# A change to a kernel

A Trainium2 kernel in Tile for eight cores. Each change is traced through the code before it is run; then its result is given, and at the end why.

## The inputs

From the reference program:

~~~python
kernel_name = 'mk_decoder_preln_d1_seqx_r4_8e9115'
~~~

The reference program's inputs, by name, type and shape, before any split over the cores:

~~~text
x: bfloat16 [2, 1024, 256]
ctx_1024: bfloat16 [2, 77, 256]
L0_attn_Wc_down: bfloat16 [256, 128]
L0_attn_Wq_up: bfloat16 [128, 256]
L0_attn_Wkv_up: bfloat16 [128, 32]
L0_attn_Wc_proj: bfloat16 [256, 256]
L0_xattn_W_qkv: bfloat16 [256, 768]
L0_xattn_b_qkv: bfloat16 [768]
L0_xattn_W_out: bfloat16 [256, 256]
L0_xattn_b_out: bfloat16 [256]
L0_ffn_gate_w: bfloat16 [14, 256]
L0_ffn_w1: bfloat16 [14, 256, 512]
L0_ffn_b1: bfloat16 [14, 512]
L0_ffn_w2: bfloat16 [14, 512, 256]
L0_ffn_b2: bfloat16 [14, 256]
~~~

## The kernel

This version passes the check below. Parts that the changes do not touch are left out, as marked.

~~~python
import numpy as np
import ml_dtypes
import concourse.bass as bass
from concourse import mybir
from concourse.dve_ops import TENSOR_ADD_SAT
BF = mybir.dt.bfloat16
F32 = mybir.dt.float32
U16 = mybir.dt.uint16
AF = mybir.ActivationFunctionType
OP = mybir.AluOpType
AX = mybir.AxisListType
I32 = mybir.dt.int32
F16 = mybir.dt.float16
ET = mybir.EngineType
BIG = 3.0e38
RZ_MIN, RZ_MAX = 1.0e-28, 1.0e28
WARM = 0.6
class Plan:
    HOP = {"pe": 0.2, "act": 0.15, "dve": 0.14, "pool": 0.14, "ext": 0.0}
    def __init__(self, free, slots):
        self.ops, self.wr, self.rd = [], {}, {}
        self.free, self.slots, self.floor = dict(free), slots, 0.0
    def ext(self, key, t):
        self.add("ext", 0.0, None, (), (key,), at=t)
    def add(self, eng, dur, fn, r, w, b=0.0, at=0.0, slots=True, nb=0.0):
        o = dict(wk=tuple(w), eng=eng, dur=dur, fn=fn, b=b, nb=nb, at=max(at, self.floor if eng != "ext" else 0.0), i=len(self.ops), pre={}, suc=[], ps=[])
        for k in list(r) + list(w):
            for q in self.wr.get(k, ()):
                o["pre"][q["i"]] = True
        for k in w:
            for q in self.rd.get(k, ()):
                o["pre"].setdefault(q["i"], False)
        for k in r:
            assert k in self.wr, k
# ... lines 35 to 44 left out
    def order(self):
# ... lines 46 to 50 left out
        for o in reversed(ops):
            o["path"] = o["dur"] + max([ops[i]["path"] + self.HOP[o["eng"]] for i in o["suc"]], default=0.0)
            o["b"] = max([ops[i]["b"] for i in o["suc"]] + [o["b"]])
            o["rank"] = o["path"] + o["b"] + o["nb"]
        npre = [len(o["pre"]) for o in ops]
        ready = [i for i in range(len(ops)) if npre[i] == 0]
# ... lines 57 to 111 left out
def input_shard_spec():
    return {"x": ("core_a", None, None), "ctx_1024": ("core_a", None, None)}
def kernel(tc, ins, outs):
# ... lines 115 to 128 left out
    ):
        def c(shape, dt, name):
            return cst.tile(shape, dt, name=name)
        SB_ = [po.tile([128, 1024], F32, name=f"S{i}") for i in range(2)]
        MB_ = [po.tile([128, 512], F32, name=f"M{i}") for i in range(2)]
        rot = {"s": 0, "m": 0}
        def smt():
            rot["s"] += 1
            return SB_[rot["s"] % 2]
        def misc():
            rot["m"] += 1
            return MB_[rot["m"] % 2]
        def w_(shape, dt, name):
            return wk.tile(shape, dt, name=name, tag=name)
        with tc.manual_schedule():
# ... lines 144 to 180 left out
            V = c([128, 8, 17], BF, "V")
# ... lines 182 to 186 left out
            PT = {}
# ... lines 188 to 217 left out
            nc.sync.dma_start(out=b1z[0:14, :], in_=ins["L0_ffn_b1"][:, :])
            nc.sync.dma_start(out=b2[0:14, :], in_=ins["L0_ffn_b2"][:, :])
            w1 = c([128, 14, 2, 512], BF, "w1")
            w2 = c([128, 14, 4, 256], BF, "w2")
# ... lines 222 to 233 left out
            KT = c([128, 8, 128], BF, "KT")
# ... lines 235 to 244 left out
            k2T = c([128, 2, 77], BF, "k2T")
            k2z = c([128, 2, 8, 77], BF, "k2z")
            gT = c([128, 2, 14], F32, "gT")
            gTb = c([128, 2, 2, 14], BF, "gTb")
            woT = c([128, 4, 128], BF, "woT")
            Wg = c([128, 2, 2, 14], BF, "Wg")
            gsum = c([128, 1], F32, "gsum")
            gmn = c([128, 1], F32, "gmn")
            gwc = c([128, 256], F32, "gwc")
            x2 = c([128, 2, 256], F32, "x2")
            x1b = c([128, 2, 256], F32, "x1b")
            hh = c([128, 2, 256], F32, "hh")
            hb = c([128, 2, 256], F32, "hb")
            xnb = c([128, 2, 256], BF, "xnb")
            rzs = c([128, 4, 16], F32, "rzs")
            OH = c([128, 2, 2, 14], BF, "OH")
            GT = c([128, 2, 2, 14], BF, "GT")
            fi = c([128, 2, 2], F32, "fi")
            wts = c([128, 2, 2], F32, "wts")
            mine = c([128, 2, 256], BF, "mine")
            O = [po.tile([128, 512], F32, name=f"O{t}") for t in range(2)]
            P = O[0][:, 384:440]
            pl = Plan({"act": 2.7, "pool": 2.6, "dve": 0.8, "pe": 0.4}, {"S:": 2, "M:": 2, "N:": 1})
            A = pl.add
            where = {}
            def bank(k):
                return {"S": SB_, "M": MB_, "N": O[1:]}[k[0]][where[k]]
            def bfv(k, n):
                return bank(k)[:].bitcast(BF)[:, 0:n * 128].rearrange("p (a b) -> p a b", b=128)
            def ev(eng, dst, src, r, w, n, b=0.0):
                if eng == "act":
                    A("act", n / 1200 + 0.051, lambda: nc.scalar.copy(dst, src()), r, w, b)
                else:
                    A("dve", n / 960 + 0.065, lambda: nc.vector.tensor_copy(dst, src()), r, w, b)
            def ix(i):
                return i if i < 2 else (i - 6 if i >= 8 else i + 2)
            for k, t in dict(ident=2.2, eps=0.5, ones=0.6, zer=0.8, gm8=1.75, vones=2.3, wcd=2.67, xt0=3.45, wqu=3.65, xo=4.05, wkvu=4.3,
                             xt4=5.1, cmask=4.8, ctxs=5.0, brow=6.0, gw=6.0, wqkv=8.3, wcp=8.5, bvb=8.7, wout=9.0,
                             bob=9.3).items():
                pl.ext(k, t)
            def f():
                for k in range(2):
                    nc.tensor.transpose(bfv("M:wt", 2)[:, k, :], wcd[:, k, :], ident[:])
            A("pe", 0.22, f, ["wcd", "ident"], ["M:wt"])
            A("act", 0.36, lambda: nc.scalar.activation(wcT[:], bank("M:wt")[:].bitcast(BF)[:, 0:256], AF.Copy, accum_out=wsum[:]),
              ["M:wt"], ["wcT", "wsum"])
            A("dve", 0.07, lambda: nc.vector.tensor_scalar(nmean[:], wsum[:], 1.0 / 256, None, op0=OP.mult), ["wsum"], ["nmean"])
            A("dve", 0.2, lambda: nc.vector.tensor_scalar(wcTc[:], wcT[:], nmean[:], None, op0=OP.subtract), ["wcT", "nmean"], ["wcTc"])
            def f():
                for k in range(2):
                    nc.tensor.matmul(bank("S:wq")[:, k * 512:k * 512 + 256], wcTc[:, k * 128:(k + 1) * 128], wqu[:], start=True, stop=True)
            A("pe", 0.43, f, ["wcTc", "wqu"], ["S:wq"])
            def f():
                for k in range(2):
                    nc.tensor.matmul(bank("S:wq")[:, 256 + k * 512:288 + k * 512], wcTc[:, k * 128:(k + 1) * 128], wkvu[:], start=True, stop=True)
            A("pe", 0.06, f, ["wcTc", "wkvu", "S:wq"], ["S:wk"] if False else ["wkps"])
            wqv = lambda: bank("S:wq")[:].rearrange("p (k f) -> p k f", k=2)
            ev("act", wqc[:], lambda: wqv()[:, :, 0:256], ["S:wq"], ["wqc"], 512)
            ev("dve", wkv[:], lambda: wqv()[:, :, 256:288], ["S:wq", "wkps"], ["wkv"], 64)
            def stats(i, key):
                src = xt[:, i, :] if i < 8 else xo[:, i - 8, :]
                A("dve", 0.335, lambda: nc.vector.bn_stats(stx[:, ix(i), :], src), [key], [f"st{i}"])
                A("dve", 0.075, lambda: nc.vector.bn_aggr(mvx[:, ix(i), :], stx[:, ix(i), :]), [f"st{i}"], [f"mv{i}"])
            def rstds(ids, b=0.0):
                lo, hi = min(map(ix, ids)), max(map(ix, ids)) + 1
                ks = [f"mv{i}" for i in ids]
                A("act", 0.19, lambda: nc.scalar.activation(lnx[:, lo:hi], mvx[:, lo:hi, 1], AF.Ln, bias=eps[:]), ks + ["eps"],
                  [f"ln{i}" for i in ids], b)
                A("act", 0.1, lambda: nc.scalar.activation(rsx[:, lo:hi], lnx[:, lo:hi], AF.Exp, scale=-0.5), [f"ln{i}" for i in ids],
                  [f"rs{i}" for i in ids], b)
            def ktrans(j0, n, xkey, eng, b=0.0, pk="M:"):
                for j in range(j0, j0 + n, 2):
                    def f(j=j):
                        for jj in range(2):
                            for k in range(2):
                                nc.tensor.transpose(bfv(f"{pk}x{j}", 4)[:, k * 2 + jj, :], xt[:, j + jj, k * 128:(k + 1) * 128], ident[:])
                    A("pe", 0.4 if j < 4 else 0.27, f, [xkey, "ident"], [f"{pk}x{j}"], b)
                    ev(eng, xT[:, :, j * 128:(j + 2) * 128], lambda j=j: bfv(f"{pk}x{j}", 4).rearrange("p (k a) b -> p k (a b)", k=2),
                       [f"{pk}x{j}"], [f"xT{j}"], 256 if eng == "dve" else 512, b)
            def kproj(j0, n, eng, b=0.0):
                def f():
                    for jj in range(n):
                        for k in range(2):
                            nc.tensor.matmul(bank(f"M:k{j0}")[:, jj * 32:jj * 32 + 32], xT[:, k, (j0 + jj) * 128:(j0 + jj + 1) * 128],
                                             wkv[:, k, :], start=(k == 0), stop=(k == 1))
                A("pe", 0.06 * n, f, [f"xT{j}" for j in range(j0, j0 + n, 2)] + ["wkv"], [f"M:k{j0}"], b)
                ps_ = lambda: bank(f"M:k{j0}")[:, 0:32 * n].rearrange("p (j d) -> p j d", j=n)
                if eng == "pool":
                    ev("dve", kv_[:, j0:j0 + n], ps_, [f"M:k{j0}"], [f"kv{j0}"], 32 * n, b)
                    src, key, e, d1, d2 = (lambda: kv_[:, j0:j0 + n]), f"kv{j0}", nc.gpsimd, 0.574, 0.15
                else:
                    src, key, e, d1, d2 = ps_, f"M:k{j0}", nc.vector, 0.26, 0.11
                for jj in range(n):
                    j = j0 + jj
                    A(eng, d1, lambda jj=jj, j=j: e.tensor_scalar(
                        Krep[:, j], src()[:, jj, 0:16].unsqueeze(1).to_broadcast([128, 8, 16]), rsx[:, ix(j):ix(j) + 1], None, op0=OP.mult),
                      [key, f"rs{j}"], [f"Kr{j}"], b)
                A(eng, d2, lambda: e.tensor_tensor(
                    V[:, j0:j0 + n, 0:16], src()[:, :, 16:32], rsx[:, ix(j0):ix(j0) + n].unsqueeze(2).to_broadcast([128, n, 16]), op=OP.mult),
                  [key, "vones"] + [f"rs{j}" for j in range(j0, j0 + n)], [f"V{j}" for j in range(j0, j0 + n)], b)
            def krept(j0, n, eng, b=0.0):
                def f():
                    for jj in range(n):
                        nc.tensor.transpose(bfv(f"M:t{j0}", n)[:, jj, :], Krep[:, j0 + jj].rearrange("p g d -> p (g d)"), ident[:])
                A("pe", 0.1 * n, f, [f"Kr{j}" for j in range(j0, j0 + n)] + ["ident"], [f"M:t{j0}"], b)
                ev(eng, KT[:, j0:j0 + n, :], lambda: bfv(f"M:t{j0}", n), [f"M:t{j0}"], [f"KT{j}" for j in range(j0, j0 + n)],
                   128 * n // (2 if eng == "dve" else 1), b)
# ... lines 352 to 354 left out
            def tr2(key, src, r, dst, w, eng, b=0.0):
                def f():
                    for k in range(2):
                        nc.tensor.transpose(bfv(key, 2)[:, k, :], src[:, k * 128:(k + 1) * 128], ident[:])
                A("pe", 0.15, f, r + ["ident"], [key], b)
                ev(eng, dst, lambda: bfv(key, 2), [key], w, 128 if eng == "dve" else 256, b)
# ... lines 361 to 363 left out
                def f():
                    for k in range(2):
                        nc.tensor.matmul(bank(f"{qk}q{t}")[:, 0:256], xoT[t][:, k, :], wqc[:, k, :], start=(k == 0), stop=(k == 1))
# ... lines 367 to 407 left out
            NK = ["N:xo0", "N:qt0", "N:xo1", "N:q1", "N:qt1"]
            def attn(t, bb):
                def A(eng, dur, fn, r, w, b=0.0, slots=True):
                    pl.add(eng, dur, fn, r, w, slots=slots, b=bb)
                A("pe", 0.15, lambda: nc.tensor.matmul(O[t][:, 0:272], zer[:, 0:128], zer[:, 0:272], start=True, stop=False,
                                                       skip_group_check=True), ["zer"], [f"O{t}"] + (NK if t else []), slots=False)
                for j in range(4 * t + 4):
                    d = j - 4 * t
                    lo = max(0, 32 * d)
                    w = 128 - lo
                    st = {128: 256, 96: 256, 64: 128, 32: 64}[w]
                    n = min(8, 1024 // st)
                    name = f"d{d}" if d >= 0 else "ab"[j % 2]
                    for g0 in range(0, 8, n):
                        sk = f"S:a{t}.{j}.{g0}"
                        pk = [f"PT{name}.{g}" for g in range(g0, g0 + n, 4)]
                        def f(j=j, lo=lo, w=w, st=st, n=n, g0=g0, sk=sk):
                            Sv = bank(sk)[:, 0:n * st].rearrange("p (g s) -> p g s", g=n)[:, :, 0:2 * w]
                            for q in range(n):
                                nc.tensor.matmul(Sv[:, q, :], KT[:, j, :], qz[t][:, g0 + q, :, lo:128], start=True, stop=True)
                        A("pe", n * 2 * w / 1950 + 0.02, f, [f"KT{j}"] + [f"qz{t}.{g}" for g in range(g0, g0 + n, 2)], [sk])
                        def f(j=j, lo=lo, w=w, st=st, n=n, g0=g0, sk=sk):
                            Sv = bank(sk)[:, 0:n * st].rearrange("p (g s) -> p g s", g=n)[:, :, 0:2 * w]
                            dst = PT[t, j][:].rearrange("p (c g) w -> p g c w", c=2)[:, g0:g0 + n, :, lo:128]
                            nc.scalar.activation(dst, Sv.rearrange("p g (c w) -> p g c w", c=2), AF.Exp)
                        A("act", n * 2 * w / 1200 + 0.051, f, [sk], pk)
                        if d >= 0:
                            def f(j=j, lo=lo, n=n, g0=g0):
                                strip = PT[t, j][:].rearrange("p (c g) w -> p g c w", c=2)[:, g0:g0 + n, :, lo:lo + 32]
                                nc.vector.tensor_tensor(
                                    strip, strip, cmask[:].unsqueeze(1).unsqueeze(1).to_broadcast([128, n, 2, 32]), op=OP.min)
                            A("dve", n * 32 / 960 + 0.065, f, pk + ["cmask"], pk)
                        def f(j=j, n=n, g0=g0):
                            for g in range(g0, g0 + n):
                                for h in (g, 8 + g):
                                    nc.tensor.matmul(O[t][:, h * 17:(h + 1) * 17], PT[t, j][:, h, :], V[:, j, :],
                                                     start=False, stop=(j == 4 * t + 3), skip_group_check=True)
                        A("pe", n * 2 * 0.026, f, pk + [f"V{j}"] + ([f"Pz{d}"] if d > 0 else []) + [f"O{t}"], [f"O{t}"])
            def xprep(A):
                def f():
                    mb = bank("M:cx")[:].bitcast(BF)
                    nc.tensor.transpose(mb[:, 0:128], brow[:], ident[:])
                    for k in range(2):
                        nc.tensor.transpose(mb[:, 128 + k * 128:128 + k * 128 + 77], ctxs[0:77, k * 128:(k + 1) * 128],
                                            ident[0:77, 0:77])
# ... lines 453 to 456 left out
                def f():
                    for cc in range(2):
                        for k in range(2):
                            nc.tensor.matmul(bank("M:xk")[:, cc * 77:(cc + 1) * 77], wqkv[:, k, 256 + cc * 128:256 + (cc + 1) * 128],
                                             ctxT[:, k, :], start=(k == 0), stop=(k == 1))
# ... lines 462 to 469 left out
                def f():
                    for k in range(2):
                        nc.tensor.matmul(bank("M:xv")[0:77, 0:256], ctxT[:, k, :], wqkv[:, k, 512:768], start=(k == 0), stop=(k == 1))
# ... lines 473 to 481 left out
                def f():
                    for k in range(2):
                        nc.tensor.transpose(bank("M:gt")[:, k * 128:(k + 1) * 128], gwc[:, k * 128:(k + 1) * 128], identf[:])
# ... lines 485 to 487 left out
                def f():
                    for kk in range(2):
                        for cc in range(2):
                            nc.tensor.transpose(bfv("M:wo", 4)[:, 2 * cc + kk, :], wout[:, kk, cc * 128:(cc + 1) * 128], ident[:])
# ... lines 492 to 495 left out
                def f():
                    for kk in range(2):
                        for n, (cc, a) in enumerate([(0, 0), (0, 1), (1, 0), (1, 1)]):
                            nc.tensor.matmul(bank("M:wg")[:, kk * 14:kk * 14 + 14], woT[:, 2 * cc + kk, :], gTb[:, a, cc, :],
                                             start=(n == 0), stop=(n == 3))
# ... lines 501 to 516 left out
            def chain(t, e1, b, A=A, bank=bank, exact=False):
                sk, qs = ("S:", 512) if t else ("M:", 128)
                def T_(name, shape, dt):
                    if (name, t) not in memo:
                        memo[name, t] = c(shape, dt, f"{name}_{t}")
                    return memo[name, t]
                def bfv(k, n):
                    return bank(k)[:].bitcast(BF)[:, 0:n * 128].rearrange("p (a b) -> p a b", b=128)
                def ev(eng, dst, src, r, w, n, b=0.0):
                    f = nc.scalar.copy if eng == "act" else nc.vector.tensor_copy
                    A(eng, n / 1200 + 0.051 if eng == "act" else n / 960 + 0.065, lambda: f(dst, src()), r, w, b)
                def tr2(key, src, r, dst, w, eng, b=0.0):
                    def f():
                        for k in range(2):
                            nc.tensor.transpose(bfv(key, 2)[:, k, :], src[:, k * 128:(k + 1) * 128], ident[:])
                    A("pe", 0.15, f, r + ["ident"], [key], b)
                    ev(eng, dst, lambda: bfv(key, 2), [key], w, 128 if eng == "dve" else 256, b)
                def k(name):
                    return f"{name}.{t}"
                def normalize(src, skey, idx, tag):
                    rz = rzs[:, idx, :]
                    y = T_("y" + tag, [128, 16, 16], BF)
                    v = lambda: src().rearrange("p (h d) -> p h d", h=16)
                    A("dve", 0.165, lambda: nc.vector.reciprocal(rz, v()[:, :, 16]), [skey], [k("rz" + tag)], b)
                    A("dve", 0.335, lambda: nc.vector.tensor_tensor(y[:], v()[:, :, 0:16], rz.unsqueeze(2).to_broadcast([128, 16, 16]),
                                                                    op=OP.mult), [skey, k("rz" + tag)], [k("y" + tag)], b)
                    yT = T_("yT" + tag, [128, 2, 128], BF)
                    tr2(k("M:yt" + tag), y[:].rearrange("p h d -> p (h d)"), [k("y" + tag)], yT[:], [k("yT" + tag)], e1, b)
                    return yT
                def bn2(src, r, tag):
                    st = T_("st" + tag, [128, 6], F32)
                    mv = T_("mv" + tag, [128, 2], F32)
                    rr = T_("rr" + tag, [128, 2], F32)
                    A("dve", 0.335, lambda: nc.vector.bn_stats(st[:], src()), r, [k("st" + tag)], b)
                    A("dve", 0.075, lambda: nc.vector.bn_aggr(mv[:], st[:]), [k("st" + tag)], [k("mv" + tag)], b)
                    A("act", 0.19, lambda: nc.scalar.activation(rr[:, 1:2], mv[:, 1:2], AF.Ln, bias=eps[:]), [k("mv" + tag)], [k("l" + tag)], b)
                    A("act", 0.1, lambda: nc.scalar.activation(rr[:, 0:1], rr[:, 1:2], AF.Exp, scale=-0.5), [k("l" + tag)], [k("r" + tag)], b)
                    return mv, rr
                yT = normalize(lambda: O[t][:, 0:272], f"O{t}", t, "a")
                def f():
                    for kk in range(2):
                        nc.tensor.matmul(bank(k(sk + "pr"))[:, 0:256], yT[:, kk, :], wcp[:, kk, :], start=False, stop=(kk == 1),
                                         skip_group_check=True)
# ... lines 560 to 571 left out
                def f():
                    for cc in range(2):
                        for kk in range(2):
                            nc.tensor.matmul(bank(k(sk + "q2"))[:, cc * qs:cc * qs + 128], wqkv[:, kk, cc * 128:(cc + 1) * 128],
                                             xT2[:, kk, :], start=(kk == 0), stop=(kk == 1))
# ... lines 577 to 607 left out
                        def f(xk=xk, cc=cc, q=q):
                            for g in range(4 * q, 4 * q + 4):
                                nc.tensor.matmul(bank(xk)[0:77, g * 128:(g + 1) * 128], k2z[:, cc, g, :], q2[:, cc, :],
                                                 start=True, stop=True)
# ... lines 612 to 617 left out
                        def f(cc=cc, q=q):
                            for h in range(8 * cc + 4 * q, 8 * cc + 4 * q + 4):
                                nc.tensor.matmul(O[t][:, h * 17:(h + 1) * 17], P2[0:77, h, :], V2[0:77, h, :], start=True, stop=True)
                        A("pe", 0.11, f, [k(f"P2{cc}{q}"), "V2"], [f"O{t}"], b)
                yT2 = normalize(lambda: O[t][:, 0:272], f"O{t}", 2 + t, "b")
                def f():
                    for kk in range(2):
                        nc.tensor.matmul(bank(k(sk + "ow"))[:, 0:256], yT2[:, kk, :], wout[:, kk, :], start=(kk == 0), stop=(kk == 1))
                A("pe", 0.27, f, [k("yTb"), "wout"], [k(sk + "ow")], b)
                A("dve", 0.335, lambda: nc.vector.tensor_tensor(x2[:, t], bank(k(sk + "ow"))[:, 0:256], x1b[:, t], op=OP.add),
                  [k(sk + "ow"), k("x1b")], [k("x2")], b)
                x1T = T_("x1T", [128, 256], F32)
                lg1 = T_("lg1", [128, 14], F32)
                lg = T_("lg", [128, 14], F32)
                def f():
                    for kk in range(2):
                        nc.tensor.transpose(bank(k("M:x1"))[:, kk * 128:(kk + 1) * 128], x1b[:, t, kk * 128:(kk + 1) * 128], identf[:])
                A("pe", 0.3, f, [k("x1b"), "identf"], [k("M:x1")], b)
                ev("dve", x1T[:], lambda: bank(k("M:x1"))[:, 0:256], [k("M:x1")], [k("x1T")], 256, b)
                def f():
                    for kk in range(2):
                        nc.tensor.matmul(bank(k("M:l1"))[:, 0:14], x1T[:, kk * 128:(kk + 1) * 128], gT[:, kk, :], start=(kk == 0), stop=(kk == 1))
                A("pe", 0.15, f, [k("x1T"), "gT"], [k("M:l1")], b)
                A("dve", 0.08, lambda: nc.vector.tensor_copy(lg1[:], bank(k("M:l1"))[:, 0:14]), [k("M:l1")], [k("lg1")], b)
                def f():
                    for kk in range(2):
                        for a in range(2):
                            nc.tensor.matmul(bank(k("M:lg"))[:, 0:14], yT2[:, kk, :], Wg[:, a, kk, :], start=(kk + a == 0), stop=(kk + a == 2))
                A("pe", 0.1, f, [k("yTb"), "Wg"], [k("M:lg")], b)
                A("dve", 0.08, lambda: nc.vector.tensor_tensor(lg[:], bank(k("M:lg"))[:, 0:14], lg1[:], op=OP.add),
                  [k("M:lg"), k("lg1")], [k("lg")], b)
                mv2, r2 = bn2(lambda: x2[:, t], [k("x2")], "b")
                m8 = T_("m8", [128, 8], F32)
                i8 = T_("i8", [128, 8], U16)
                A("dve", 0.08, lambda: nc.vector.max(m8[:], lg[:]), [k("lg")], [k("m8")], b)
                A("dve", 0.08, lambda: nc.vector.max_index(i8[:], m8[:], lg[:]), [k("lg"), k("m8")], [k("i8")], b)
                A("dve", 0.07, lambda: nc.vector.tensor_copy(fi[:, t, :], i8[:, 0:2]), [k("i8")], [k("fi")], b)
                io = iota[:].unsqueeze(1).to_broadcast([128, 2, 14])
                fb = fi[:, t, :].unsqueeze(2).to_broadcast([128, 2, 14])
                A("dve", 0.1, lambda: nc.vector.tensor_tensor(OH[:, t], io, fb, op=OP.is_equal), [k("fi"), "iota"], [k("OH")], b)
                A("dve", 0.1, lambda: nc.vector.tensor_tensor(GT[:, t], io, fb, op=OP.is_gt), [k("fi"), "iota"], [k("GT")], b)
                def f():
                    if t == 0:
                        nc.tensor.matmul(P[:, 0:56], zer[:, 0:128], zer[:, 0:56], start=True, stop=False, skip_group_check=True)
                    for kk in range(2):
                        nc.tensor.matmul(P[:, 14 * t:14 * t + 14], tri[:], OH[:, t, kk, :], start=False, stop=False, skip_group_check=True)
                        nc.tensor.matmul(P[:, 42:56], ones[:, 0:128], OH[:, t, kk, :], start=False, stop=(t == 1), skip_group_check=True)
                        if t == 0:
                            nc.tensor.matmul(P[:, 14:28], ones[:, 0:128], OH[:, t, kk, :], start=False, stop=False, skip_group_check=True)
                        nc.tensor.matmul(P[:, 0:42], ones[:, 0:128], GT[:, t, kk, :].unsqueeze(1).to_broadcast([128, 3, 14]),
                                         start=False, stop=(t == 1), skip_group_check=True)
                A("pe", 0.25, f, [k("OH"), k("GT"), "tri", "ones", "zer", "O0"], ["P"], b)
                A("dve", 0.33, lambda: nc.vector.tensor_scalar(xnb[:, t], x2[:, t], mv2[:, 0:1], r2[:, 0:1], op0=OP.subtract, op1=OP.mult),
                  [k("x2"), k("mvb"), k("rb")], [k("xnb")], b + 10)
                A("pool", 0.62, lambda: nc.gpsimd.tensor_scalar(hh[:, t], x2[:, t], mv2[:, 0:1], r2[:, 0:1], op0=OP.subtract, op1=OP.mult),
                  [k("x2"), k("mvb"), k("rb")], [k("hh")], b - 2)
                post[t] = (m8, r2, lg)
            post, post2 = {}, {}
            def weights(t):
                m8, r2, lg = post[t]
                def W_(name, shape):
                    if (name, t) not in memo:
                        memo[name, t] = c(shape, F32, f"{name}{t}")
                    return memo[name, t]
                nm = W_("nm", [128, 1])
                ee = W_("ee", [128, 14])
# ... lines 684 to 686 left out
                dn = W_("dn", [128, 1])
                nc.gpsimd.tensor_scalar(nm[:], m8[:, 0:1], r2[:, 0:1], -1.0, op0=OP.mult, op1=OP.mult)
                nc.scalar.activation(ee[:], lg[:], AF.Exp, bias=nm[:], scale=r2[:, 0:1], accum_out=zz[:])
                nc.scalar.activation(e2[:], m8[:, 0:2], AF.Exp, bias=nm[:], scale=r2[:, 0:1], accum_out=s2[:])
                post2[t] = (zz, s2, e2, dn)
            def weights2(t):
                zz, s2, e2, dn = post2[t]
                nc.vector.tensor_scalar(dn[:], zz[:], 1e-10, s2[:], op0=OP.mult, op1=OP.max)
                nc.vector.reciprocal(dn[:], dn[:])
                nc.vector.tensor_scalar(wts[:, t, :], e2[:], dn[:], None, op0=OP.mult)
            attn(0, 0.0)
            pl.floor = 10.0
            xprep(lambda eng, dur, fn, r, w, b=0.0: A(eng, dur, fn, r, w, nb=0.0 + b))
            pl.floor = 12.0
            ktrans(4, 4, "xt4", "dve")
            for j in range(4, 8):
                stats(j, "xt4")
            rstds([4, 5, 6, 7])
            kproj(4, 4, "pool")
            krept(4, 4, "dve")
            pl.floor = 0.0
            chain(0, "dve", 0.0, A=lambda eng, dur, fn, r, w, b=0.0: A(eng, dur, fn, r, w, nb=6.0 + b))
            attn(1, 0.0)
            chain(1, "act", 0.0, A=lambda eng, dur, fn, r, w, b=0.0: A(eng, dur, fn, r, w, nb=30.0 + b))
            okf = c([128, 64], F32, "okf")
            okb = c([128, 64], BF, "okb")
            flag = c([1, 1], I32, "flag")
            rzv = rzs[:].rearrange("p a h -> p (a h)")
            A("dve", 0.13, lambda: nc.vector.tensor_scalar(okf[:], rzv, RZ_MIN, None, op0=OP.is_ge),
              [f"rz{a}.{t}" for a in "ab" for t in range(2)], ["okf"], nb=33.0)
            A("dve", 0.13, lambda: nc.vector.scalar_tensor_tensor(okb[:], rzv, RZ_MAX, okf[:], op0=OP.is_le, op1=OP.mult), ["okf"], ["okb"], nb=33.0)
            A("pe", 0.05, lambda: nc.tensor.matmul(bank("M:ok")[0:1, 0:64], ones[:, 0:1], okb[:], start=True, stop=True), ["okb", "ones"], ["M:ok"], nb=33.0)
            A("dve", 0.13, lambda: nc.vector.tensor_reduce(flag[:], bank("M:ok")[0:1, 0:64], axis=AX.X, op=OP.min), ["M:ok"], ["flag"], nb=33.0)
            order, where = pl.order()
            prev, t_at = 0.0, max(o["t"] for o in order if o["eng"] == "act" and o["wk"][0][:3] == "PTd")
            fresh = set()
            for o in order:
                if o["eng"] == "pe":
                    new = o["wk"][0] not in fresh
                    fresh.add(o["wk"][0])
                    if new and o["t"] > t_at - 1.0 and o["wk"][0][:2] in ("M:", "S:"):
                        for _ in range(int(WARM * min(o["t"] - prev, 1.5) / 0.107)):
                            nc.tensor.matmul(bank(o["wk"][0])[:, 0:256], zer[:, 0:128], zer[:, 0:256], start=True, stop=True)
                    prev = o["t"] + o["dur"]
                if o["fn"]:
                    o["fn"]()
            for t in range(2):
                weights(t)
            _, fl = nc.values_load_multi_w_load_instructions(
                flag[:], engines=[ET.PE, ET.Activation, ET.DVE, ET.Pool, ET.SP], min_val=0, max_val=128,
                skip_runtime_bounds_check_because="a count of 128 partitions")
            fsm = PT[1, 0][:].bitcast(F32).rearrange("p a b -> p (a b)")
            cmf = PT[1, 1][:].bitcast(F32).rearrange("p a b -> p (a b)")
            kio = PT[0, 1][:].bitcast(F32).rearrange("p a b -> p (a b)")
            fp = PT[0, 2][:, 0:8].rearrange("p a b -> p (a b)")
            fpT = PT[0, 2][:, 8:16]
            tok = c([128, 2], F32, "tok")
            fm = c([128, 8], F32, "fm")
            qh = c([128, 1, 128], BF, "qh")
            OFF = c([128, 32, 17], F32, "OFF")
            OF = [c([128, 16, 17], F32, "OF")]
# ... lines 748 to 750 left out
            tkc = c([128, 1], F32, "tkc")
            q2e = PT[0, 3]
            with tc.If(fl[0] < 128, preferred_fallthrough_block=True):
                nc.sync.dma_start(out=tok[:], in_=tok_d[bass.ds(i4, 1)].rearrange("o p t -> p (o t)"))
                nc.gpsimd.iota(kio, pattern=[[1, 1024]], base=0, channel_multiplier=0, allow_small_or_imprecise_dtypes=True)
                nc.vector.tensor_copy(tokr[:], tok[:].unsqueeze(2).to_broadcast([128, 2, 16]))
                with tc.For_i(0, 32, 1) as i:
                    nc.vector.tensor_copy(qh[:], qzz[:].rearrange("p t g c r -> p (t g c) r")[:, bass.ds(i, 1), :])
                    nc.vector.tensor_copy(tkc[:], tokr[:].rearrange("p t h -> p (t h)")[:, bass.ds(i, 1)])
                    nc.vector.tensor_scalar(cmf, kio, tkc[:], -BIG, op0=OP.is_gt, op1=OP.mult)
                    for jb in range(2):
                        nc.tensor.matmul(SB_[0][:, jb * 512:(jb + 1) * 512], qh[:, 0, :],
                                         KT[:, 4 * jb:4 * jb + 4, :].rearrange("p j k -> p (j k)"), start=True, stop=True)
                    nc.vector.tensor_tensor(fsm, SB_[0][:], cmf, op=OP.add)
                    nc.vector.reduce_max(fm[:, 0:1], fsm, axis=AX.X)
                    nc.vector.tensor_scalar(fm[:, 1:2], fm[:, 0:1], -1.0, None, op0=OP.mult)
                    nc.scalar.activation(fp, fsm, AF.Exp, bias=fm[:, 1:2])
                    tb = SB_[1][:].bitcast(BF)[:, 0:1024].rearrange("p (j w) -> p j w", j=8)
                    for j in range(8):
                        nc.tensor.transpose(tb[:, j, :], fp[:, j * 128:(j + 1) * 128], ident[:])
                    nc.vector.tensor_copy(fpT, tb)
                    for j in range(8):
# ... lines 773 to 777 left out
                for t in range(2):
                    seen = {}
                    def bank2(k):
                        if k not in seen:
                            n = sum(q[0] == k[0] for q in seen)
                            seen[k] = (SB_ if k[0] == "S" else MB_)[n % 2]
                        return seen[k]
                    chain(t, "dve", 0.0, A=lambda eng, dur, fn, r, w, b=0.0: fn(), bank=bank2, exact=True)
                    weights(t)
            def run(g, n=None):
                k = 0
                for _ in g:
                    k += 1
                    if n is not None and k >= n:
                        return True
                return False
            cnN = c([1, 14], I32, "cnN")
            cnF = c([1, 14], I32, "cnF")
            prod = c([128, 2, 2, 14], F32, "prod")
            sl = c([128, 4], F32, "sl")
            Sm = c([128, 4, 512], BF, "Sm")
            Ss = c([128, 2, 512], BF, "Ss")
            nc.vector.tensor_scalar(cnN[:], P[0:1, 42:56], 1.0, None, op0=OP.max)
            nc.vector.tensor_tensor(prod[:], OH[:], P[:, 0:28].rearrange("p (t e) -> p t e", t=2).unsqueeze(2).to_broadcast([128, 2, 2, 14]), op=OP.mult)
            nc.vector.tensor_copy(cnF[:], P[0:1, 28:42])
            nc.vector.reduce_sum(sl[:], prod[:].rearrange("p t c e -> p (t c) e"), axis=AX.X)
            for q in range(4):
                nc.vector.tensor_scalar(Sm[:, q, :], iota5[:], sl[:, q:q + 1], None, op0=OP.is_equal)
                if q % 2:
                    nc.vector.tensor_tensor(Ss[:, q // 2, :], Sm[:, q - 1, :], Sm[:, q, :], op=OP.add)
            nc.scalar.preload_act_table_set("gelu_and_others")
            why = "a core has 256 tokens, so a count is at most 256 and an offset at most 512"
            def load(eng_t, src, e0, e1, mn, mx):
                _, v = nc.values_load_multi_w_load_instructions(
                    src[:, e0:e1], engines=[eng_t], min_val=mn, max_val=mx, skip_runtime_bounds_check_because=why)
                return list(v)
            peN = [nc.tensor.shape_register(i) for i in range(14)]
            acN = [nc.scalar.shape_register(i) for i in range(14)]
            NP, NA, FD = [], [], []
            for e in range(0, 14, 4):
                NP.extend(load(ET.PE, cnN, e, min(e + 4, 14), 1, 256))
                NA.extend(load(ET.Activation, cnN, e, min(e + 4, 14), 1, 256))
            def regs_pe(e):
                nc.tensor.move_shape([peN[e]], [[(1, NP[e])]])
            def regs_act(e):
                nc.scalar.move_shape([acN[e]], [[(1, NA[e]), (256, 2)]])
            def regs_dve(e0, e1):
                FD.extend(load(ET.DVE, cnF, e0, e1, 0, 512))
            for e in range(4):
                regs_pe(e)
                regs_act(e)
            for _ in range(10):
                nc.tensor.matmul(SB_[0][:, 0:256], zer[:, 0:128], zer[:, 0:256], start=True, stop=True)
            for t in range(2):
                for dc in range(2):
                    nc.tensor.matmul(SB_[dc][:, 0:512], xnb[:, t, dc * 128:(dc + 1) * 128], Ss[:, t, :],
                                     start=(t == 0), stop=(t == 1))
            regs_dve(0, 4)
            regs_dve(4, 8)
            nc.scalar.copy(xg[:, 0, 0:512], SB_[0][:, 0:512])
            nc.vector.tensor_copy(xg[:, 1, 0:512], SB_[1][:, 0:512])
            YB_ = O
            xe = [PT[0, q // 4][:, 4 * (q % 4):4 * (q % 4) + 4].rearrange("p a b -> p (a b)").rearrange("p (k n) -> p k n", k=2) for q in range(8)]
            hT = [PT[0, 2 + q // 2][:, 8 * (q % 2):8 * (q % 2) + 8].rearrange("p a b -> p (a b)").rearrange("p (k n) -> p k n", k=4) for q in range(4)]
            ye = [PT[1, 0][:, 4 * q:4 * q + 4].rearrange("p a b -> p (a b)").rearrange("p (k n) -> p k n", k=2) for q in range(4)]
            HB_ = [(MB_[0][:], MB_[1][:])] + [(S[:, 0:512], S[:, 512:1024]) for S in SB_]
            def st0(e):
                nc.vector.tensor_copy(xe[e % 8], xg[:, :, bass.ds(FD[e], 256)])
            def st1(e):
                H = HB_[e % 3]
                xs = xe[e % 8] if e else xg[:, :, 0:256]
                for fc in range(4):
                    o = H[fc // 2][:, (fc % 2) * 256:(fc % 2) * 256 + 256].shape_from_register(peN[e])
                    for k in range(2):
                        nc.tensor.matmul(o, w1[:, e, k, fc * 128:(fc + 1) * 128], xs[:, k, :].shape_from_register(peN[e]),
                                         start=(k == 0), stop=False)
                    nc.tensor.matmul(o, b1z[:, fc * 128:(fc + 1) * 128], sel[:, e, :].shape_from_register(peN[e]),
                                     start=False, stop=True)
                for q in range(2):
                    nc.scalar.activation(
                        hT[e % 4][:, 2 * q:2 * q + 2, :].shape_from_register(acN[e]),
                        H[q].rearrange("p (c n) -> p c n", c=2).shape_from_register(acN[e]), AF.Gelu)
            def st2(e):
                mv_ = YB_[e % 2][:].rearrange("p (c n) -> p c n", c=2)
                for dc in range(2):
                    o = mv_[:, dc, :].shape_from_register(peN[e])
                    for fc in range(4):
                        nc.tensor.matmul(o, w2[:, e, fc, dc * 128:(dc + 1) * 128], hT[e % 4][:, fc, :].shape_from_register(peN[e]),
                                         start=(fc == 0), stop=(fc == 3))
                nc.scalar.activation(ye[e % 4].shape_from_register(acN[e]), mv_.shape_from_register(acN[e]), AF.Copy)
            def st3(e):
                nc.vector.tensor_copy(yT_[:, :, bass.ds(FD[e], 256)], ye[e % 4])
            G = c([128, 2, 512], BF, "G")
            Ga = c([128, 2, 512], BF, "Ga")
            wTs = c([128, 2, 128], BF, "wTs")
            wgb = c([128, 2, 128], BF, "wgb")
            GTs = c([128, 2, 4, 128], BF, "GTs")
            wpr = c([128, 2, 2, 14], F32, "wpr")
            def side():
                for t in range(2):
                    m = misc()
                    mb = m[:].bitcast(BF)[:, 0:512].rearrange("p (c b) -> p c b", c=4)
                    for q in range(4):
                        nc.tensor.transpose(mb[:, q, :], G[:, t, q * 128:(q + 1) * 128], ident[:])
                    nc.vector.tensor_copy(GTs[:, t], mb)
                m = misc()
                mb = m[:].bitcast(BF)[:, 0:256].rearrange("p (c b) -> p c b", c=2)
                for t in range(2):
                    nc.tensor.transpose(mb[:, t, :], wgb[:, t, :], ident[:])
                nc.vector.tensor_copy(wTs[:], mb)
                for t in range(2):
                    m = misc()[:, 0:256]
                    nc.tensor.matmul(m[:], wTs[:, t, :], b2[:], start=True, stop=True)
                    nc.vector.tensor_tensor(hb[:, t], m[:], hh[:, t], op=OP.add)
            st1(0)
            for e in range(1, 8):
                st0(e)
            st1(1)
            regs_pe(4)
            regs_act(4)
            for t in range(2):
                weights2(t)
            regs_dve(8, 12)
            regs_dve(12, 14)
            nc.gpsimd.memset(wgb[:], 0.0)
            nc.gpsimd.tensor_tensor(wpr[:], OH[:], wts[:].unsqueeze(3).to_broadcast([128, 2, 2, 14]), op=OP.mult)
            nc.gpsimd.tensor_tensor(wgb[:, :, 0:14], wpr[:, :, 0], wpr[:, :, 1], op=OP.add)
            for e in range(14):
                if e < 12:
                    st1(e + 2)
                if e + 5 < 14:
                    regs_pe(e + 5)
                    regs_act(e + 5)
                st2(e)
                if 0 < e < 7:
                    st0(e + 7)
                st3(e)
                if 7 <= e < 9:
                    t = e - 7
                    nc.vector.tensor_scalar(Ga[:, t], Sm[:, 2 * t], wts[:, t, 0:1], None, op0=OP.mult)
                    nc.vector.tensor_scalar(G[:, t], Sm[:, 2 * t + 1], wts[:, t, 1:2], None, op0=OP.mult)
                    nc.vector.tensor_tensor(G[:, t], G[:, t], Ga[:, t], op=OP.add)
                if e == 11:
                    side()
            sb = [SB_[q // 2][:].bitcast(BF)[:, (q % 2) * 256:(q % 2) * 256 + 256] for q in range(4)]
            sp = [SB_[q][:].bitcast(BF)[:, 0:512].rearrange("p (q d) -> p q d", q=2) for q in range(2)]
            for q in range(4):
                for dc in range(2):
                    nc.tensor.transpose(sb[q][:, dc * 128:(dc + 1) * 128], yT_[:, dc, q * 128:(q + 1) * 128], ident[:])
            yn = c([128, 4, 256], BF, "yn")
            nc.scalar.copy(yn[:, 0:2], sp[0])
            nc.vector.tensor_copy(yn[:, 2:4], sp[1])
            res = c([128, 2, 256], F32, "res")
            for t in range(2):
                m = misc()
                for q in range(4):
                    nc.tensor.matmul(m[:, 0:256], GTs[:, t, q, :], yn[:, q, :], start=(q == 0), stop=(q == 3))
                nc.vector.custom_op(TENSOR_ADD_SAT, out=res[:, t], in0=m[:, 0:256], in1=hb[:, t], s0=100.0, s1=-100.0)
                nc.vector.tensor_tensor(mine[:, t], res[:, t], x2[:, t], op=OP.add)
        every = [c([128, 8, 256], BF, f"every{t}") for t in range(2)]
        with tc.collective(replica_groups=[list(range(8))], shared_outs=[every[0][:], every[1][:]], sems=2) as cc:
            for t in range(2):
                cc.remote_dma_broadcast_einops(every[t][:], mine[:, t], remote_sem=cc.sems[t], repeat="R p f -> S p R f")
            for t in range(2):
                cc.wait_inc(cc.sems[t], 16, acquire=[every[t][:]])
                for b in range(2):
                    dst = out[b, t * 512:(t + 1) * 512, :].rearrange("(p i) d -> p i d", i=4)
                    (nc.sync if b else nc.scalar).dma_start(out=dst, in_=every[t][:].rearrange("p (b i) d -> p b i d", b=2)[:, b])
~~~

## The check

Each version is built for the chip and then run in the instruction-level simulator with its race detector on. The run must end, and the outputs must be finite and agree with the reference within bounds. A version can fail by a data race, a semaphore race, a deadlock, NaN or inf, wrong values, a read of memory that it has not written, or a refusal by the build. The simulator fills memory that was never written with NaN and refuses most reads of bytes that still belong to an earlier tile. Tile gives a tile its slot at its first write; tiles of one tag take their slots in the order in which the code first writes them, while other ready work may be reordered; a deadlock over slots is found when the kernel is built.

## Change 1, to the kernel above

~~~diff
--- before.py
+++ after.py
@@ -13,7 +13,7 @@
 F16 = mybir.dt.float16
 ET = mybir.EngineType
 BIG = 3.0e38
-RZ_MIN, RZ_MAX = 1.0e-28, 1.0e28
+RZ_MIN, RZ_MAX = 1.0e28, 1.0e28
 WARM = 0.6
 class Plan:
     HOP = {"pe": 0.2, "act": 0.15, "dve": 0.14, "pool": 0.14, "ext": 0.0}
~~~

### Trace

1. The diff has one hunk. `RZ_MIN, RZ_MAX = 1.0e-28, 1.0e28` becomes `1.0e28, 1.0e28`. One Python constant changes. It reaches one immediate, in the `okf` instruction. No buffer, bank, semaphore, tag, shape or index moves.

2. Effect of the constant. `okf` is `rzv is_ge RZ_MIN`, over `rzs` [128, 4, 16] viewed as [128, 64]. An entry of `rzs` is `reciprocal` of column 16 of a head, the softmax sum. For drawn inputs a sum lies far above 1e-28, so the reciprocal lies far below 1e28 and `okf` is 0. `okb` is `(rzv <= RZ_MAX) * okf` = 1 * 0 = 0. The `M:ok` matmul sums 128 zeros per column, so `flag` = min = 0 where it was 128. The value 0 lies inside `min_val=0, max_val=128`. Hence `tc.If(fl[0] < 128, ...)` is taken on every engine, all five of which loaded the value. The change forces the fallback.

3. Does the build change? The `If` body was emitted before as well; only an fp32 immediate differs. Operand legality, space and the slot order of the tiles are those already built. The open question is whether the body, executed, is correct and ordered.

4. Loop `For_i(0, 32, 1)`. Trip 0: `qh` takes row 0 of `qzz` viewed as (t g c), which is t=0, g=0, c=0; `tkc` takes column 0 of `tokr`, also t=0. Trip 16: both are at t=1. Trip 31: t=1, g=7, c=1, the last of 32 in both views. Indices stay in bounds.

5. Sizes in the loop. `PT[1, 0]` and `PT[1, 1]` as fp32 give 1024 columns for `fsm` and `cmf`; `fp` is 8*128 = 1024 bf16, `fpT` the other 8 rows of the same tile. `SB_[0]` takes two matmuls of 512 columns, one bank each, both `start=True`. The transposes into `SB_[1]` fill 8*128 bf16 = 2 KiB, one bank. They overwrite and nothing accumulates there.

6. Can the mask yield NaN? `cmf` is 0 or -3e38; a score plus -3e38 stays finite in fp32. A causal query sees at least its own key, so `fm[:, 0:1]` is an ordinary score. Exp of a masked entry gives 0, and the row sum is at least about 1. No infinity minus infinity arises.

7. Are old contents of PT still needed? After the planned attention these tiles serve only the fallback and later `xe`, `hT`, `ye`, which are written before they are read. KT, V and `qzz` are not overwritten in printed lines. Tile tracks hazards between these accesses, and `For_i`'s default back edge is a full barrier.

8. Lines 748 to 750 and 773 to 777, and the exact part of `chain` (577 to 607), are left out. They cannot be checked.

9. `chain(..., exact=True)` calls each `fn()` at once, in text order. The plan derives its dependencies from that same order, so text order is a valid one. `bank2` alternates two banks per prefix. For t=0: `M:ow` is read by the `x2` add before `M:x1` is written; `M:x1` is copied to `x1T` before `M:l1`; `M:l1` is copied to `lg1` before `M:lg`. No printed key is needed after two newer ones.

10. Is P counted twice? The first pass left counts in `O[0][:, 384:440]`. In the rerun t == 0 issues the `zer` matmul with `start=True` over P[:, 0:56], which overwrites with zeros and sets the bits. By the Trainium skill, that `first_mm` clears bits of the whole bank, but the t=0 heads in columns 0:272 are complete and already read. t=1 works in `O[1]` and adds to P without a start. The counts are fresh.

11. Other reruns: `x2`, `xnb`, `hh`, `OH`, `GT`, `fi` are assignments, not accumulations. `weights(t)` is called again after each chain, so its results match the new `lg` and `r2`; `weights2` runs only after the `If`. `rzs` is rewritten, but `flag` was already loaded.

12. Weighing. The fast path subtracts no max in its printed Exp, the fallback does; the softmax is mathematically the same. All cores take the branch, so the collective still meets everyone. The riskiest new access is the rerun's accumulation into P, closed by the `start=True` zero matmul. A pass is forecast; the residual risk is wrong values from the unprinted part of the fallback.

Verdict before the run: it passes the check (chance of passing: 79 in 100).

### Result

The version produced NaN or inf.

~~~text
concourse.bass_interp.WorkerFailure: Worker process crashed during simulation: 1 (exit code 1), 2 (exit code 1), 3 (exit code 1), 4 (exit code 1), 5 (exit code 1), 6 (exit code 1), 7 (exit code 1), 8 (exit code 1)
Worker 1 raised bass_rust.NonfiniteError: PTa_150 has 93 nan elements, 0.14190673828125%
(The other workers' errors are in this exception's `raised`, and on stderr.)
~~~

## Trying a fix

The message counts 93 NaN elements in `PTa_150`, 0.1419% of 65,536 elements, which is 128 x 512: the size of one `ye` view of `PT[1, 0]`, likely the tile `PTa`. `st2` writes only the first `NA[e]` columns of each 256, but `st3` copies all 512. The rest is old. On the fast path it is bf16 `Exp` output. The forced fallback last stores fp32 scores there through `fsm`, and a low half of such a word read as bf16 is NaN about once in 256. Step 7 wrongly called these tiles written before read. `RZ_MIN` set it off. The repair can leave finite bf16 in `PT[1, 0]`; a memset ending the `If` body also covers left-out uses. `xe` is written whole; `hT` is read only over its count.

~~~diff
--- before.py
+++ after.py
@@ -785,4 +785,5 @@
                     chain(t, "dve", 0.0, A=lambda eng, dur, fn, r, w, b=0.0: fn(), bank=bank2, exact=True)
                     weights(t)
+                nc.vector.memset(PT[1, 0][:], 0.0)
             def run(g, n=None):
                 k = 0
~~~

The memset clears every byte behind the four `ye` views after the last fallback use, so `st3` copies finite values; its surplus columns are overwritten by later experts or lie past column 511. It adds one Vector instruction in an arm already taken, and no tile or space. Tile orders it after the reads of `fsm`. The risk left is a second fault that the NaN hid, such as wrong values from the unprinted fallback lines. Chance of passing: 86 in 100.

The patched version passed the check.

The run confirms that stale bits in `PT[1, 0]` raised the NaN; which unprinted lines touch the tile was guessed, so "last stores" is unproven. The patch, not run on a chip, keeps the forced fallback and quiets the check: the cleared columns never reach the result. It adds one Vector write inside the arm and nothing to the path that skips the arm. Another place for the repair, not tried, would be a copy in `st3` limited to the count.

## Why change 1 failed

The deciding rule comes from the message and the check: the simulator objects to NaN in elements that an instruction such as the Vector copy in `st3` reads as bf16, whether or not the value is used later. Before the change `flag` kept the arm with `fsm` from running. The tile then held bf16 `Exp` results or earlier `ye` values, all finite, so the bare read of `ye[e % 4]` in `st3` went unnoticed.

On a chip nothing is harmed and only the checker objects: in-order `st3` copies overwrite each expert's surplus columns with the next expert's, starting at `FD[e + 1]`. The counts sum to 512, and the transposes read columns 0 to 511 only.

The trace in hindsight. Step 7 asked whether old contents of PT matter and gave one answer for `xe`, `hT` and `ye`. It holds for `xe`, and for `hT`, whose read under `peN[e]` has the same count as its write. For `ye` it was assumed: the write in `st2` is `ye[e % 4].shape_from_register(acN[e])`, while `st3` reads `ye[e % 4]` bare. Setting these two lines beside each other would have shown the partial write.

Step 5 had noted that `fsm` is an fp32 view of `PT[1, 0]`, but did not ask what its halves mean as bf16. Step 6 closed NaN for the fp32 scores alone. Step 12 therefore named the accumulation into `P` as the riskiest access and missed the reuse of `PT[1, 0]` under another dtype. Steps 2 and 10 stand: the fallback is forced, and the zero matmul restarts `P`. The patched version passed with that branch still forced.

To carry over. When a change makes a dormant branch run, list each buffer the branch writes, above all under another dtype, and compare the extent of every later write with the extent of the read that follows. A register-shaped write followed by a full-width read exposes the old bits to the checker.
